# A change to a kernel

A Trainium2 kernel in raw Bass. Each change is traced through the code before it is run; then its result is given, and at the end why.

## The inputs

The reference program's inputs, by name, type and shape:

~~~text
L0_attn_x: float32 [8, 1024, 128]
L0_attn_cos: float32 [256, 128]
L0_attn_sin: float32 [256, 128]
L0_attn_Wq: float32 [128, 1024]
L0_attn_Wk: float32 [128, 3072]
L0_attn_Wv: float32 [128, 3072]
L0_attn_Wb: float32 [128, 24]
L0_attn_Wa: float32 [128, 8]
L0_attn_A_log: float32 [8]
L0_attn_dt_bias: float32 [8]
L0_attn_conv_q: float32 [1024, 4]
L0_attn_conv_k: float32 [3072, 4]
L0_attn_conv_v: float32 [3072, 4]
L0_attn_Wg: float32 [128, 1024]
L0_attn_rms_weight: float32 [128]
L0_attn_Wo: float32 [1024, 128]
L0_ffn_centroids: float32 [8, 128]
L0_ffn_Wp: float32 [128, 128]
L0_ffn_bp: float32 [128]
L0_ffn_W1: float32 [8, 128, 512]
L0_ffn_b1: float32 [8, 512]
L0_ffn_W2: float32 [8, 512, 128]
L0_ffn_b2: float32 [8, 128]
~~~

## The kernel

This version passes the check below. Parts that the changes do not touch are left out, as marked.

~~~python
from contextlib import ExitStack
import concourse.bass as bass
from concourse import mybir
ALU = mybir.AluOpType
ACT = mybir.ActivationFunctionType
AX = mybir.AxisListType
F32 = mybir.dt.float32
P = 128
NB, NT = 8, 1024
NHEAD = 8
NHH = 3
TAPS = 4
HALO = TAPS - 1
CT = 32
R = CT * NHH
NSC = NB * NT // P
CPS = P // CT
NCH = NSC * CPS
TILES = NHEAD * (1 + 2 * NHH)
BK = CT
NBK = R // BK
SLOTS = 14
assert SLOTS * CPS == TILES
LH = 4
STEPS = 8
INV_AT = {1: 0, 3: 1, 4: 2, 6: 3, 8: 4, 10: 5, 12: 6, 13: 7}
PIECE = min(512, NCH * NHEAD)
NPC = NCH * NHEAD // PIECE
PBANK, CLOSE = [0, 1], (19, 53)
# ... lines 30 to 32 left out
STAGES = ["W0", "H", "H1", "H2", "W1", "H", "H1", "H2"]
assert len(STAGES) == STEPS
EPS_L2 = 1e-6
EPS_RMS = 1e-5
EPS_LN = 1e-5
NE, FF = 8, 512
FC = NE * FF // P
FT = 512
FQ = FT // P
MAX_NORM = 0.95
def need(eng, sem, value):
    if isinstance(value, int) and value <= 0:
        return
    eng.wait_ge(sem, value)
def known(value, low, high):
    return not isinstance(value, int) or low <= value < high
def over(ap, shape, axis):
    return ap.unsqueeze(axis).broadcast_to(shape)
def tile_of(m):
    nv = NHH * NHEAD
    if m < nv:
        return "v", m % NHH, m // NHH
    m -= nv
    if m < nv:
        return "k", m % NHH, m // NHH
    return "q", 0, m - nv
# ... lines 59 to 63 left out
    after = (k[:, None] > tok[None, :]).astype(np.float32)
# ... lines 65 to 85 left out
C_ID, C_AFTER, C_UPTO, C_EARLY, C_FIRST = 0, P, 2 * P, 3 * P, 4 * P
C_MERGE = C_FIRST + BK
C_UNIT = C_MERGE + 2 * BK
C_PERM = C_UNIT + BK
C_SIGN = C_PERM + P
C_KEEP = C_SIGN + 1
C_LOWER = C_KEEP + NSC
C_ALL = C_LOWER + NE * NE
def attention_part(nc, x, Wq, Wk, Wv, Wb, Wa, A_log, dt_bias, conv_q, conv_k, conv_v, Wg, rms_weight, Wo,
                   consts, x1):
    ctx = ExitStack()
    with ctx:
        def sb(name, shape):
            return ctx.enter_context(nc.sbuf_tensor(name, shape, F32))
        def pb(name, shape):
            return ctx.enter_context(nc.psum_tensor(name, shape, F32))
        def sem(name):
            return ctx.enter_context(nc.semaphore(name))
        def sems(name, n=2):
            return [sem(f"{name}{k}") for k in range(n)]
        xf = x.rearrange("b t d -> (b t) d")
        exd = nc.dram_tensor("exd", (NCH * NHEAD, CT * CT), F32, kind="Internal").ap()
        C = sb("C", [P, C_ALL])
        ident = C[:, C_ID:C_ID + P]
        after = C[R:P, C_AFTER:C_AFTER + R]
# ... lines 111 to 117 left out
        WQ = sb("WQ", [P, NHEAD, P])
        WK = sb("WK", [P, NHH * NHEAD, P])
        WV = sb("WV", [P, NHH * NHEAD, P])
        WG = sb("WG", [P, NHEAD * P])
        WO = sb("WO", [P, NHEAD, P])
        CWQ = sb("CWQ", [P, NHEAD, TAPS])
        CWK = sb("CWK", [P, NHH * NHEAD, TAPS])
        CWV = sb("CWV", [P, NHH * NHEAD, TAPS])
# ... lines 126 to 129 left out
        BETA = sb("BETA", [P, NCH, NHEAD])
        TAIL = sb("TAIL", [P, NCH, NHEAD])
        HEADD = sb("HEADD", [P, NCH, NHEAD])
        WHOLE = sb("WHOLE", [P, NCH, NHEAD])
        G = TAIL
        pctx = ExitStack()
        with pctx:
            def psb(name, shape):
                return pctx.enter_context(nc.sbuf_tensor(name, shape, F32))
            XL = psb("XL", [P, 2, 4, P])
            XLT = psb("XLT", [P, 2, 4 * P])
            RAW = psb("RAW", [P, 2, 16, CT])
            WALL = psb("WALL", [P, 4, CT])
            AEXP = psb("AEXP", [P, NHEAD])
            DTB = psb("DTB", [P, NHEAD])
            Y = psb("Y", [P, NCH, NHEAD])
            U_ = psb("U_", [P, NCH, NHEAD])
            Z = psb("Z", [P, NCH, NHEAD])
            Z2 = psb("Z2", [P, NCH, NHEAD])
            SPAN = psb("SPAN", [P, CT, CT])
            EXS = psb("EXS", [P, 2, CT * CT])
            NEX = NCH * NHEAD // P
            PXT = pctx.enter_context(nc.psum_tensor("PXT", [P, 2, 512], F32))
            PRW = pctx.enter_context(nc.psum_tensor("PRW", [P, 2, 512], F32))
            PTB = pctx.enter_context(nc.psum_tensor("PTB", [P, 2, 512], F32))
# ... lines 155 to 161 left out
            NLOAD = NB * NT // 512
            flat = lambda t: t[:, :, :].rearrange("p a b -> p (a b)")
            NW = 19
            with nc.Block() as block:
# ... lines 166 to 196 left out
                def _(pool):
                    pool.memset(WALL[:, :, :], 0.0).then_inc(wz, 1)
                    pool.memset(ones[:, :], 1.0).then_inc(wz, 1)
                    pool.memset(half4[:, :], 0.5).then_inc(wz, 1)
                    pool.memset(mhalf[:, :], -0.5).then_inc(wz, 1)
                    pool.wait_ge(w_in, 16 * NW)
                    pool.wait_ge(wz, 4)
                    pool.tensor_tensor(SPAN[R:P], over(C[R:P, C_AFTER + R:C_AFTER + P], [CT, CT, CT], 2),
                                       over(upto[:, R:P], [CT, CT, CT], 1), ALU.mult).then_inc(span_sb, 1)
                @block.tensor
                def _(pe):
# ... lines 208 to 233 left out
                    for w in range(NEX):
                        for f in range(2):
                            k = 4 * NPC + 2 * w + f
                            pe.wait_ge(tab_sb, k - 1)
                            pe.matmul(PTB[:, f], flat(G)[R:P, P * w:P * w + P],
                                      SPAN[R:P, CT // 2 * f:CT // 2 * f + CT // 2].rearrange("p a b -> p (a b)"), start=True, stop=True).then_inc(tab_ps, 1)
                @block.scalar
                def _(act):
                    act.wait_ge(w_in, 16 * NW)
                    act.activation(AEXP[:, :], AEXP[:, :], ACT.Exp).then_inc(ta, 1)
                    with act.Fori(0, NLOAD // 2) as t:
                        for b in range(2):
                            n = 2 * t + b
                            act.wait_ge(xlt_ps, n + 1)
                            act.activation(XLT[:, b], PXT[:, b], ACT.Copy).then_inc(xlt_sb, 1)
                            act.wait_ge(raw_sb, n + 1)
                            act.activation(BETA[:, bass.ds(n * 16, 16), :], RAW[:, b, :, 0:NHEAD], ACT.Tanh, scale=0.5).then_inc(bt_sb, 1)
                    act.wait_ge(tv, 1)
                    act.activation(flat(U_), flat(U_), ACT.Exp, scale=-1.0).then_inc(ta, 1)
# ... lines 253 to 257 left out
                    for k in range(3 * NPC, 4 * NPC):
                        act.wait_ge(tab_ps, k + 1)
                        act.activation(flat(BETA)[:, PIECE * (k - 3 * NPC):PIECE * (k - 3 * NPC) + PIECE], PTB[:, k % 2, 0:PIECE], ACT.Copy).then_inc(tab_sb, 1)
                    for w in range(NEX):
                        need(act, ex_out[w % 2], 16 * (w // 2))
# ... lines 263 to 266 left out
                def _(dve):
# ... lines 268 to 282 left out
                    dve.wait_ge(tv, 2)
                    dve.reciprocal(z, z2).then_inc(tv, 1)
                    dve.wait_ge(tv, 3)
                    dve.tensor_tensor(z, z, u, ALU.mult).then_inc(tv, 1)
# ... lines 287 to 304 left out
                    dve.wait_ge(bt_sb, NLOAD)
                    dve.tensor_scalar(flat(BETA), flat(BETA), 1.0, None, ALU.add).then_inc(prep, 1)
                    dve.tensor_scalar(WO[:, :, :], WO[:, :, :], rms[:, 0:1], None, ALU.mult)
                    dve.wait_ge(prep, 5)
                    dve.wait_ge(tab_sb, 4 * NPC)
                    dve.tensor_scalar(flat(HEADD), flat(HEADD), sign, None, ALU.mult)
                    dve.tensor_tensor(flat(TAIL)[0:R], flat(TAIL)[0:R], flat(BETA)[0:R], ALU.mult).then_inc(prep, 1)
                    dve.wait_ge(prep, 6)
        XR = sb("XR", [P, 2, P])
        XRES = sb("XRES", [P, 2, P])
        XT = sb("XT", [P, 2, HALO + P])
        KQ = sb("KQ", [P, 2, NHEAD, CPS, P])
        VT = sb("VT", [P, 2, NHEAD, CPS, R])
        RING = 7
        CY = sb("CY", [P, RING, P])
        SSR = sb("SSR", [P, CPS, NHEAD])
        SSE = sb("SSE", [P, NHEAD])
        QSE = sb("QSE", [P, CPS, 2])
        RT = sb("RT", [P, NHEAD])
        R2 = sb("R2", [P, NHEAD])
        S1 = sb("S1", [P, NHEAD])
        KDS = sb("KDS", [P, NHEAD])
        EX = sb("EX", [R, 2, NHEAD, CT])
        E2 = sb("E2", [R, NHEAD, CT])
        EM = sb("EM", [P, NHEAD, P])
        U = sb("U", [R, 2, NHEAD, R])
        UQ = sb("UQ", [P, CPS, NHEAD, CT])
        KD = sb("KD", [R, CPS, NHEAD, P])
        VP = sb("VP", [P, 2, NHEAD, P])
# ... lines 334 to 336 left out
        XB = sb("XB", [R, NHEAD, BK])
        X3 = sb("X3", [R, NHEAD, 2 * BK])
        WB = sb("WB", [R, NHEAD, BK])
        UM = sb("UM", [R, 2, NHEAD, BK])
        T0 = sb("T0", [R, NHEAD, BK])
        T1 = sb("T1", [R, NHEAD, BK])
        GA = sb("GA", [R, NHEAD, 2 * BK])
        YF = sb("YF", [R, NHEAD, R])
        BZ = sb("BZ", [P, NHEAD, P])
        S = sb("S", [P, NHEAD, P])
        GSIL = sb("GSIL", [P, CPS, 2, P])
        OSB = sb("OSB", [P, CPS, 2, P])
        SSO = sb("SSO", [P, NHEAD])
        FA = sb("FA", [P, NHEAD])
        FB = sb("FB", [P, NHEAD])
        OG = sb("OG", [P, CPS, 2, P])
        OGT = sb("OGT", [P, NHEAD, P])
        YL = sb("YL", [P, P])
        ST = sb("ST", [P, 6])
        MV = sb("MV", [P, 2])
        RS = sb("RS", [P, 1])
        X1 = sb("X1", [P, 2, P])
        spare = sb("spare", [P, 1])
        PP = pb("PP", [P, 3, 512])
        PI = pb("PI", [P, 512])
        PB = pb("PB", [P, 512])
        PA = pb("PA", [P, LH, P])
        PK = pb("PK", [P, NHEAD, P])
        inv = PI[0:R, 0:NHEAD * BK].rearrange("p (h c) -> p h c", h=NHEAD)
        join = PB[0:R, :].rearrange("p (h c) -> p h c", h=NHEAD)
        quad = PB[:, :].rearrange("p (h c) -> p h c", h=4)
        ptile = lambda m: PP[:, PBANK[m], 0:HALO + P]
        row_bank = lambda l, h: (PA, PK)[l][0:R, h % LH]
        lanes = [slice(0, 4), slice(4, 8)]
        heads = [range(0, 4), range(4, 8)]
        e_in = sems("e_in")
        ready, begun = sem("ready"), sem("begun")
        qse_sb, um0_sb, um1_sb = sem("qse_sb"), sem("um0_sb"), sem("um1_sb")
        xr_in, xres_in, x1_out = sems("xr_in"), sems("xres_in"), sems("x1_out")
        xt_ps, xt_sb, proj_ps, tap0_sb, taps_sb, kqv_sb = (sem(n) for n in (
            "xt_ps", "xt_sb", "proj_ps", "tap0_sb", "taps_sb", "kqv_sb"))
        kr_ps, ssr_sb, sse_sb, r2_sb, rt_sb, s1_sb, kds_sb, e2_sb, em_sb, kd_sb, kk_ps, u_sb = (
            sem(n) for n in ("kr_ps", "ssr_sb", "sse_sb", "r2_sb", "rt_sb", "s1_sb", "kds_sb",
                             "e2_sb", "em_sb", "kd_sb", "kk_ps", "u_sb"))
        vr_ps, vp_sb, seed_sb, y1_sb, x1t_sb, x2t_sb, x3t_sb, inv_ps, inv_sb, diag_sb, join_ps, join_sb = (
            sem(n) for n in ("vr_ps", "vp_sb", "seed_sb", "y1_sb", "x1t_sb", "x2t_sb", "x3t_sb", "inv_ps", "inv_sb",
                             "diag_sb", "join_ps", "join_sb"))
        ks_ps, b_sb, z_ps, z_sb, o_ps, o_sb, s_ps, s_sb = (sem(n) for n in (
            "ks_ps", "b_sb", "z_ps", "z_sb", "o_ps", "ao_sb", "s_ps", "s_sb"))
        gate_ps, gsil_sb, sso_sb, fa_sb, fb_sb, og_sb, ogt_ps, ogt_sb, wo_ps, y_sb, st_sb, mv_sb, rs_sb, x1_sb = (
            sem(n) for n in ("gate_ps", "gsil_sb", "sso_sb", "fa_sb", "fb_sb", "og_sb", "ogt_ps", "ogt_sb",
                             "wo_ps", "y_sb", "st_sb", "mv_sb", "rs_sb", "x1_sb"))
        READY = 9 + CPS * NHEAD
        def all_steps(eng, program):
            for i in range(2):
                for c in range(CPS):
                    program(i, i, c)
            with eng.Fori(1, NSC // 2) as t:
                for half in range(2):
                    for c in range(CPS):
                        program(2 * t + half, half, c)
            for i in range(NSC, NSC + 2):
                for c in range(CPS):
                    program(i, i % 2, c)
        def lagged(i, half, m):
            return (i - 1, 1 - half, m + TILES) if m < 0 else (i, half, m)
        def taps_of(m):
            kind, hh, h = tile_of(m)
            return {"q": CWQ[:, h], "k": CWK[:, hh * NHEAD + h], "v": CWV[:, hh * NHEAD + h]}[kind]
        def stage_bufs(k):
            base = (Y1, Y2)[k // 4]
            return {"W0": (base, None, None), "W1": (base, None, None), "H": (base, base, T0), "H1": (base, T0, T1),
                    "H2": (base, T1, (Y2, Y3)[k // 4])}[STAGES[k]]
        def when(i, c):
            n = 4 * i + c
            ahead, prep, invn, run = n, n - 4, n - 5, n - 6
            return ahead, prep, invn, run, *(known(w, 0, NCH) for w in (ahead, prep, invn, run))
        with nc.Block() as block:
            @block.sync
            def _(sp):
                def rows(i):
                    return xf[bass.ds(i * P, P)] if not isinstance(i, int) else xf[i * P:(i + 1) * P]
                def out_rows(i):
                    return x1[bass.ds(i * P, P)] if not isinstance(i, int) else x1[i * P:(i + 1) * P]
                def program(i, half, c):
                    w = 4 * i + c - 3
                    if known(w, 0, NCH):
                        need(sp, e2_sb, 2 * (w - 1))
                        rows_of = exd[bass.ds(w * NHEAD, NHEAD)] if not isinstance(w, int) else exd[w * NHEAD:(w + 1) * NHEAD]
                        for s in range(NHH):
                            sp.dma_start(EX[s:R:NHH, (c + 1) % 2], rows_of.rearrange("h (j t) -> j h t", j=CT)).then_inc(e_in[(c + 1) % 2], 16)
                    if c == 0 and known(i + 1, 1, NSC):
                        need(sp, xt_ps, i)
                        sp.dma_start(XR[:, 1 - half], rows((i + 1) % NSC)).then_inc(xr_in[1 - half], 16)
                    if c == 1 and known(i - 2, 0, NSC):
                        need(sp, y_sb, i - 2)
                        sp.dma_start(XRES[:, half], rows(i - 2)).then_inc(xres_in[half], 16)
                    if c == 3 and known(i - 2, 0, NSC):
                        sp.wait_ge(x1_sb, i - 1)
                        sp.dma_start(out_rows(i - 2), X1[:, half]).then_inc(x1_out[half], 16)
# ... lines 437 to 441 left out
            def _(pe):
                def transpose_x(i, half):
                    pe.wait_ge(xr_in[half], 16 * ((i + 2 - half) // 2) if isinstance(i, int) else 8 * (i + 2 - half))
                    pe.transpose(PB[:, 0:P], XR[:, half], ident).then_inc(xt_ps, 1)
                def project(i, half, m):
                    kind, hh, h = tile_of(m)
                    T = TILES * i + m
                    if m == 0:
                        pe.wait_ge(xt_sb, 2 * i + 2)
                    need(pe, taps_sb, 3 * (T - 1) if m in CLOSE else 3 * (T - 2))
                    w = {"q": WQ[:, h], "k": WK[:, hh * NHEAD + h], "v": WV[:, hh * NHEAD + h]}[kind]
                    pe.matmul(ptile(m), w, XT[:, half], start=True, stop=True).then_inc(proj_ps, 1)
# ... lines 454 to 473 left out
                def old_state(l, run, rs, rc):
                    need(pe, s_sb, 2 * run - 1 + l)
                    if l == 0:
                        if isinstance(run, int):
                            need(pe, o_sb, run)
                        need(pe, vp_sb, min(2 * run + 3, 2 * NCH) if isinstance(run, int) else 2 * run + 3)
                    else:
                        pe.wait_ge(b_sb, 2 * run + 1)
                    for h in heads[l]:
                        mm = pe.matmul(PA[:, h % LH], KQ[:, rs, h, rc], S[:, h], start=True, stop=True)
                    mm.then_inc(ks_ps, 1)
                def rows_k(l, i, c, sc, prep, run):
                    pe.wait_ge(kqv_sb, TILES * i - (LH if l == 0 and c == 0 else 0))
                    need(pe, u_sb, 2 * prep - 1 + l)
                    need(pe, s_sb, 2 * run - 1 + l)
                    if l == 0:
                        need(pe, vp_sb, 2 * prep)
                    for h in heads[l]:
                        mm = pe.transpose(PK[:, h], KQ[:, sc, h, c], ident)
                    mm.then_inc(kr_ps, 1)
                def gram(l, c, sc, prep):
                    pe.wait_ge(kd_sb, 2 * prep + l + 1)
                    for h in heads[l]:
                        kq = KQ[:, sc, h, c]
                        mm = pe.matmul(PK[0:R, h], kq[:, 0:R], kq, start=True, stop=True)
                    mm.then_inc(kk_ps, 1)
                def solve(l, run, prep, do_prep):
                    pe.wait_ge(join_sb, 3 * run + 3)
                    pe.wait_ge(b_sb, 2 * run + 2)
                    if l == 1:
                        if do_prep:
                            pe.wait_ge(u_sb, 2 * prep + 1)
                        need(pe, s_sb, 2 * run - 1)
                    for h in heads[l]:
                        mm = pe.matmul(row_bank(l, h), YF[:, h], BZ[0:R, h], start=True, stop=True)
                    mm.then_inc(z_ps, 1)
                def read_out(run, rc):
                    pe.wait_ge(z_sb, 2 * run + 2)
                    for h in range(NHEAD):
                        g, j = h // LH, h % LH
                        mm = pe.matmul(PA[CT * j:CT * j + CT, g], UQ[:, rc, h], BZ[:, h], start=True, stop=True)
                    mm.then_inc(o_ps, 1)
                def new_state(l, run, rc, prep, do_prep):
                    if do_prep:
                        pe.wait_ge(u_sb, 2 * prep + l + 1)
                    pe.wait_ge(z_sb, 2 * run + 2)
                    for h in heads[l]:
                        mm = pe.matmul(PK[:, h], KD[:, rc, h], BZ[0:R, h], start=True, stop=True)
                    mm.then_inc(s_ps, 1)
                def rows_v(l, c, sc, prep, run, do_run):
                    if l == 0:
                        if do_run:
                            pe.wait_ge(o_sb, run + 1)
                        need(pe, vp_sb, 2 * prep - 1)
                    else:
                        pe.wait_ge(u_sb, 2 * prep + 1)
                        if do_run:
                            pe.wait_ge(s_sb, 2 * run + 1)
                    for h in heads[l]:
                        mm = pe.transpose(row_bank(l, h), VT[:, sc, h, c], ident)
                    mm.then_inc(vr_ps, 1)
                def side_bank_free(i, c, run, do_run):
                    if c == 3 and known(i - 2, 0, NSC):
                        pe.wait_ge(y_sb, i - 1)
                    if c == 0 and known(i - 2, 0, NSC):
                        pe.wait_ge(gsil_sb, 2 * (i - 1))
                    if c == 0 and known(i, 1, NSC + 1):
                        pe.wait_ge(xt_sb, 2 * i + 2)
                    need(pe, join_sb, min(3 * run, 3 * NCH) if isinstance(run, int) else 3 * run)
                def program(i, half, c):
# ... lines 544 to 550 left out
                    for k in range(SLOTS):
# ... lines 552 to 567 left out
                        if k == 4 and do_run:
                            pe.wait_ge(join_sb, 3 * run + 1)
                            pe.sem_inc(begun, 1)
                            hi = slice(2 * BK, R)
                            for h in range(NHEAD):
                                mm = pe.matmul(join[BK:2 * BK, h, 0:BK], GA[hi, h, BK:2 * BK], Y3[hi, h], start=True, stop=True)
                            mm.then_inc(join_ps, 1)
                        if k == 6 and do_run:
                            pe.wait_ge(join_sb, 3 * run + 2)
                            pe.wait_ge(diag_sb, NBK * (run + 1))
                            for h in range(NHEAD):
                                mm = pe.matmul(join[0:BK, h], GA[:, h, 0:BK], YF[:, h, BK:R], start=True, stop=True)
                            mm.then_inc(join_ps, 1)
                        if k in (7, 9) and do_prep:
                            gram(k // 9, c, sc, prep)
                        if k in (8, 9) and do_run:
                            solve(k - 8, run, prep, do_prep)
                        if k == 11 and do_run:
                            read_out(run, rc)
                        if k in (10, 11) and do_run:
                            new_state(k - 10, run, rc, prep, do_prep)
# ... lines 589 to 602 left out
                        if k in (8, 10) and gate_now:
                            l = (k - 8) // 2
                            if l == 0:
                                if do_run:
                                    pe.wait_ge(join_sb, 3 * run + 3)
                                if known(i - 2, 0, NSC):
                                    pe.wait_ge(y_sb, i - 1)
# ... lines 610 to 622 left out
                        if k == 12 and next_x:
                            if gate_now:
                                pe.wait_ge(gsil_sb, 2 * i)
                            transpose_x(i + 1, 1 - half)
                pe.wait_ge(ready, READY)
                transpose_x(0, 0)
                all_steps(pe, program)
            @block.scalar
            def _(act):
                def program(i, half, c):
# ... lines 633 to 636 left out
                    for k in range(SLOTS):
                        if do_inv and k in INV_AT and INV_AT[k] in (0, 4):
                            act.wait_ge(inv_ps, STEPS * invn + INV_AT[k] + 1)
                            act.activation(WB[:, :, :], inv, ACT.Copy).then_inc(inv_sb, 1)
                        if known(i, 0, NSC):
                            m = SLOTS * c + k
                            T = TILES * i + m
                            act.wait_ge(proj_ps, T + 1)
                            need(act, kqv_sb, T - RING + 1)
                            act.activation(CY[:, m % RING], ptile(m)[:, 0:P], ACT.Copy, scale=taps_of(m)[:, 0:1]).then_inc(tap0_sb, 1)
                        if k in (1, 3) and do_prep:
                            l = k // 2
                            act.wait_ge(kr_ps, 2 * prep + l + 1)
                            need(act, qse_sb, i - 1)
                            for h in heads[l]:
                                op = act.activation(EM[:, h], PK[:, h], ACT.Square, accum_out=SSR[:, c, h:h + 1])
                            op.then_inc(ssr_sb, 1)
                        if k in (0, 1) and out_now:
                            need(act, o_sb, run)
# ... lines 656 to 660 left out
                        if k == 2 and do_run:
                            act.wait_ge(join_ps, 3 * run + 1)
                            act.activation(GA[BK:2 * BK, :, 0:BK], join[BK:2 * BK, :, 0:BK], ACT.Copy, scale=-1.0)
                            act.activation(GA[2 * BK:R], join[2 * BK:R], ACT.Copy, scale=-1.0).then_inc(join_sb, 1)
                        if k == 4 and do_run:
                            act.wait_ge(join_ps, 3 * run + 2)
                            need(act, z_ps, 2 * run)
                            act.activation(YF[BK:2 * BK, :, 2 * BK:R], join[BK:2 * BK, :, 0:BK], ACT.Copy).then_inc(join_sb, 1)
                        if k in (5, 7) and do_prep:
                            l = k // 7
                            act.wait_ge(kds_sb, 2 * prep + l + 1)
                            need(act, s_ps, 2 * (prep - 4) + l + 1)
                            for h in heads[l]:
                                op = act.activation(KD[:, c, h], PK[0:R, h], ACT.Copy, scale=KDS[0:R, h:h + 1])
                            op.then_inc(kd_sb, 1)
                        if k == 6 and do_run:
                            act.wait_ge(join_ps, 3 * run + 3)
                            act.activation(YF[0:BK, :, BK:R], join[0:BK], ACT.Copy).then_inc(join_sb, 1)
                        if k in (8, 9) and do_run:
                            l = k - 8
                            act.wait_ge(z_ps, 2 * run + l + 1)
                            act.activation(BZ[0:R, lanes[l]], (PA[0:R, :], PK[0:R, 0:LH])[l], ACT.Copy).then_inc(z_sb, 1)
                        if k == 11 and do_run:
                            act.wait_ge(o_ps, run + 1)
                            if rc == 0:
                                need(act, og_sb, 2 * (i - 1))
                            act.activation(OSB[:, rc], PA[:, 0:2], ACT.Copy).then_inc(o_sb, 1)
                        if k in (8, 10) and out_now:
                            q, l = i - 2, (k - 8) // 2
                            act.wait_ge(ogt_ps, 2 * q + l + 1)
                            act.wait_ge(sso_sb, 2 * q + 2)
                            to = OGT[:, :, 2 * CT * l:2 * CT * l + 2 * CT].rearrange("p h (c t) -> p c h t", c=2)
                            act.activation(to, PB[:, :].rearrange("p (c h t) -> p c h t", c=2, h=NHEAD), ACT.Copy).then_inc(ogt_sb, 1)
                        if k in (8, 10) and gate_now:
                            q, l = i - 1, (k - 8) // 2
                            act.wait_ge(gate_ps, 2 * q + l + 1)
                            need(act, og_sb, 2 * q)
                            act.activation(GSIL[:, 2 * l:2 * l + 2], PB[:, :].rearrange("p (c g d) -> p c g d", c=2, g=2), ACT.Silu).then_inc(gsil_sb, 1)
                        if k in (12, 13) and do_prep:
                            l = k - 12
                            act.wait_ge(vr_ps, 2 * prep + l + 1)
                            act.wait_ge(rt_sb, prep + 1)
                            need(act, b_sb, 2 * (prep - 2) + l + 1)
                            for h in heads[l]:
# ... lines 705 to 707 left out
                        if known(j, 0, NSC):
                            T = TILES * j + m
# ... lines 710 to 713 left out
                            to = {"v": VT[:, jh, h, :, hh:R:NHH], "k": KQ[:, jh, h, :, hh:R:NHH], "q": KQ[:, jh, h, :, R:P]}[kind]
                            act.activation(to, CY[:, m % RING].rearrange("p (c t) -> p c t", c=CPS), ACT.Silu).then_inc(kqv_sb, 1)
                act.wait_ge(ready, READY)
                all_steps(act, program)
            @block.vector
            def _(dve):
                def tap(j, m, s):
                    T = TILES * j + m
                    dve.wait_ge(tap0_sb, T + 1)
                    need(dve, taps_sb, 3 * T + s - 1)
                    dve.scalar_tensor_tensor(CY[:, m % RING], ptile(m)[:, s:s + P], taps_of(m)[:, s:s + 1], CY[:, m % RING],
                                             ALU.mult, ALU.add).then_inc(taps_sb, 1)
                def inv_out(w, k):
                    dve.wait_ge(inv_ps, STEPS * w + k + 1)
                    base, _, to = stage_bufs(k)
                    if k == 7:
                        need(dve, diag_sb, NBK * w)
                        need(dve, join_ps, 3 * w - 1)
                    dve.tensor_tensor(to[:, :, :], base[:, :, :], inv, ALU.subtract).then_inc(inv_sb, 1)
                def flip(to, of):
                    return dve.transpose(to[:, :, :].rearrange("p h c -> p (h c)"), of[:, :, :].rearrange("p h c -> p (h c)"))
                def add_state(l, run, part, parts):
                    if part == 0:
                        dve.wait_ge(s_ps, 2 * run + l + 1)
                    for h in heads[l][LH // parts * part:LH // parts * (part + 1)]:
                        op = dve.scalar_tensor_tensor(S[:, h], S[:, h], WHOLE[:, run, h:h + 1], PK[:, h], ALU.mult, ALU.add)
                    if part == parts - 1:
                        op.then_inc(s_sb, 1)
                def group(i, half, c, k, part):
# ... lines 743 to 753 left out
                    if do_inv and INV_AT.get(k) == 7 and part == 1:
                        dve.wait_ge(inv_sb, STEPS * invn + 8)
                        need(dve, join_ps, 3 * (invn - 1) + 1)
                        for b in range(2):
                            r = slice(BK * b, BK * b + BK)
                            op = dve.transpose(X3[r, :, r], Y3[r, :, :])
                        op.then_inc(x3t_sb, 1)
                    if k in (0, 1) and known(run - 1, 0, NCH):
                        add_state(1, run - 1, 2 * k + part, 4)
                    if k in (3, 5) and do_prep and part == 0:
                        l = k // 5
                        dve.wait_ge(ssr_sb, 2 * prep + l + 1)
                        need(dve, rt_sb, prep)
                        dve.tensor_scalar(SSE[:, lanes[l]], SSR[:, c, lanes[l]], EPS_L2, None, ALU.add).then_inc(sse_sb, 1)
                    if k in (3, 5) and do_prep and part == 1:
                        l = k // 5
                        dve.wait_ge(sse_sb, 2 * prep + l + 1)
                        need(dve, kds_sb, 2 * prep - 1 + l)
                        dve.reciprocal(R2[0:R, lanes[l]], SSE[0:R, lanes[l]]).then_inc(r2_sb, 1)
                    if k == 10 and c == 3 and do_prep and part == 1:
                        dve.wait_ge(ssr_sb, 2 * prep + 2)
                        for j in range(LH):
                            op = dve.tensor_scalar(QSE[CT * j:CT * j + CT], SSR[R:P, :, j:NHEAD:LH], EPS_L2, None, ALU.add)
                        op.then_inc(qse_sb, 1)
                    if k in (2, 5) and do_run:
                        l = k // 5
                        if part == 0:
                            dve.wait_ge(ks_ps, 2 * run + l + 1)
# ... lines 782 to 804 left out
                    if k in (7, 9) and do_prep:
# ... lines 806 to 810 left out
                        else:
                            dve.tensor_tensor(UQ[0:R, c, lanes[l]], PK[0:R, lanes[l], R:P], EM[0:R, lanes[l], R:P], ALU.mult).then_inc(u_sb, 1)
                    if k == 11 and do_run:
                        add_state(0, run, part, 2)
                    if k == 13 and out_now and part == 1:
                        q = i - 2
                        dve.wait_ge(wo_ps, q + 1)
                        dve.wait_ge(xres_in[half], 8 * (q + 2 - half) if not isinstance(q, int) else 16 * ((q + 2) // 2))
                        dve.tensor_tensor(YL[:, :], PB[:, 0:P], XRES[:, half], ALU.add).then_inc(y_sb, 1)
                    if k == 0 and norm_now and part == 0:
                        dve.wait_ge(y_sb, i - 1)
# ... lines 822 to 839 left out
                def program(i, half, c):
                    ahead, prep, invn, run, do_ahead, do_prep, do_inv, do_run = when(i, c)
                    rc, par = (c - 2) % 4, c % 2
                    out_now = c == 2 and known(i - 2, 0, NSC)
                    gate_now = c == 3 and known(i - 1, 0, NSC)
                    next_x = c == 3 and known(i + 1, 1, NSC)
                    for k in range(SLOTS):
                        j, jh, m = lagged(i, half, SLOTS * c + k - 1)
                        taps = known(j, 0, NSC)
                        if taps:
                            tap(j, m, 1)
                        group(i, half, c, k, 0)
                        if taps:
                            tap(j, m, 2)
                        group(i, half, c, k, 1)
                        if taps:
                            tap(j, m, 3)
                def x_in(i, half):
                    dve.wait_ge(xt_ps, i + 1)
                    dve.tensor_copy(XT[:, half, HALO:], PB[:, 0:P]).then_inc(xt_sb, 1)
                    dve.tensor_scalar(XT[:, half, 0:HALO], XT[:, 1 - half, P:], C[:, bass.ds(C_KEEP + i % NSC, 1)],
                                      None, ALU.mult).then_inc(xt_sb, 1)
                dve.memset(XT[:, :, :], 0.0).then_inc(ready, 1)
                dve.memset(S[:, :, :], 0.0).then_inc(ready, 1)
                dve.memset(YF[:, :, :], 0.0).then_inc(ready, 1)
                dve.memset(GA[:, :, :], 0.0).then_inc(ready, 1)
                dve.memset(VP[R:P, 0], 0.0).then_inc(ready, 1)
                dve.memset(VP[R:P, 1], 0.0).then_inc(ready, 1)
                dve.memset(X3[:, :, :], 0.0).then_inc(ready, 1)
                dve.memset(KDS[:, :], 0.0).then_inc(ready, 1)
                dve.memset(RT[:, :], 0.0).then_inc(ready, 1)
                for b in range(CPS):
                    for h in range(NHEAD):
                        dve.tensor_copy(UQ[R:P, b, h], ident[R:P, R:P]).then_inc(ready, 1)
                dve.wait_ge(ready, READY)
                x_in(0, 0)
                all_steps(dve, program)
            @block.gpsimd
            def _(pool):
                def program(i, half, c):
                    ahead, prep, invn, run, do_ahead, do_prep, do_inv, do_run = when(i, c)
                    par = c % 2
                    if do_run:
                        pool.wait_ge(inv_sb, STEPS * (run + 1))
                        need(pool, z_ps, 2 * run)
                        for b in range(NBK):
                            r = slice(BK * b, BK * b + BK)
                            pool.tensor_tensor(YF[r, :, r], Y3[r, :, :], over(ones[r, 0:BK], [BK, NHEAD, BK], 1), ALU.mult).then_inc(diag_sb, 1)
                            pool.wait_ge(diag_sb, NBK * run + b + 1)
                    if c == 3 and known(i - 2, 0, NSC):
                        pool.wait_ge(mv_sb, 2 * (i - 1))
                        need(pool, x1_sb, i - 2)
                        pool.tensor_tensor(RS[:, :], MV[:, 1:2], mhalf[:, 0:1], ALU.pow).then_inc(rs_sb, 1)
                    if c == 2 and known(i - 2, 0, NSC):
                        pool.wait_ge(fa_sb, 2 * (i - 1))
                        need(pool, og_sb, 2 * (i - 2))
                        pool.tensor_tensor(FB[:, :], FA[:, :], mhalf[:, :], ALU.pow).then_inc(fb_sb, 1)
                    if do_prep:
                        for l in range(2):
                            hs = lanes[l]
                            pool.wait_ge(r2_sb, 2 * prep + l + 1)
                            pool.tensor_tensor(S1[0:R, hs], R2[0:R, hs], BETA[0:R, prep, hs], ALU.mult).then_inc(s1_sb, 1)
                            need(pool, kd_sb, 2 * prep - 1 + l)
                            pool.tensor_tensor(KDS[0:R, hs], R2[0:R, hs], TAIL[0:R, prep, hs], ALU.mult).then_inc(kds_sb, 1)
                            pool.wait_ge(e_in[c % 2], 48 * (2 * (i - 1) + c // 2 + 1))
                            pool.wait_ge(s1_sb, 2 * prep + l + 1)
                            pool.tensor_tensor(E2[:, hs], EX[:, c % 2, hs], over(S1[0:R, hs], [R, LH, CT], 2), ALU.mult).then_inc(e2_sb, 1)
                            pool.wait_ge(e2_sb, 2 * prep + l + 1)
                            need(pool, u_sb, 2 * prep - 1 + l)
                            pool.tensor_tensor(EM[0:R, hs, 0:R].rearrange("p h (t s) -> p h t s", s=NHH), over(E2[:, hs], [R, LH, CT, NHH], 3),
                                               over(earlier[:, 0:R].rearrange("p (t s) -> p t s", s=NHH), [R, LH, CT, NHH], 1), ALU.mult)
                            pool.tensor_tensor(EM[0:R, hs, R:P], E2[:, hs], over(earlier[:, R:P], [R, LH, CT], 1), ALU.mult).then_inc(em_sb, 1)
                        need(pool, vp_sb, 2 * prep)
                        pool.wait_ge(sse_sb, 2 * prep + 2)
                        pool.tensor_tensor(RT[:, :], SSE[:, :], half4[:, :], ALU.pow).then_inc(rt_sb, 1)
                        pool.wait_ge(u_sb, 2 * prep + 2)
                        pool.wait_ge(rt_sb, prep + 1)
                        need(pool, inv_sb, STEPS * (prep - 1) + 4)
                        need(pool, x1t_sb, prep)
                        for b in range(NBK):
                            r = slice(BK * b, BK * b + BK)
                            pool.tensor_tensor(Y1[r, :, :], U[r, par, :, r], over(first[r, :], [BK, NHEAD, BK], 1), ALU.mult).then_inc(seed_sb, 1)
                            pool.wait_ge(seed_sb, NBK * prep + b + 1)
                        pool.tensor_tensor(Y1[:, :, :], Y1[:, :, :], over(unit, [R, NHEAD, BK], 1), ALU.add).then_inc(y1_sb, 1)
                        for lv, made in ((0, um0_sb), (1, um1_sb)):
                            need(pool, inv_ps, STEPS * (prep - 1) + 4 * lv + 1)
                            for b in range(NBK):
                                r = slice(BK * b, BK * b + BK)
                                pool.tensor_tensor(UM[r, lv], U[r, par, :, r], over(merge[lv][r, :], [BK, NHEAD, BK], 1), ALU.mult).then_inc(made, 1)
                                pool.wait_ge(made, NBK * prep + b + 1)
                pool.wait_ge(ready, READY)
                all_steps(pool, program)
def ffn_part(nc, x1, cent, Wp, bp, W1, b1, W2, b2, consts, out):
    ctx = ExitStack()
    with ctx:
        def sb(name, shape):
            return ctx.enter_context(nc.sbuf_tensor(name, shape, F32))
        def pb(name, shape):
            return ctx.enter_context(nc.psum_tensor(name, shape, F32))
        def sem(name):
            return ctx.enter_context(nc.semaphore(name))
        of = out.rearrange("b t d -> (b t) d")
        NI = NB * NT // FT
        C = sb("Cf", [P, C_ALL])
# ... lines 944 to 949 left out
        WP = sb("WP", [P, P])
        BP = sb("BP", [P, 1])
        CEN = sb("CEN", [NE, P])
        CSQ = sb("CSQ", [NE, P])
        cs = sb("cs", [NE, 4])
        CT_ = sb("CT_", [P, NE])
        CTQ = sb("CTQ", [P, NE])
        CNS = sb("CNS", [P, 2, NE])
# ... lines 958 to 960 left out
        XI = sb("XI", [P, 2, FQ, P])
        XIT = sb("XIT", [P, 2, FT])
        XH = sb("XH", [P, FT])
# ... lines 964 to 966 left out
        CMP = sb("CMP", [P, FQ, NE, NE])
        CM2 = sb("CM2", [P, FQ, NE, NE])
        COMB = sb("COMB", [P, 2, FQ, NE])
        CBT = sb("CBT", [NE, FT])
        ACC = sb("ACC", [P, 2, FQ, P])
        HS = sb("HS", [P, 3, FT])
        ST = sb("STf", [P, FQ, 6])
        MV = sb("MVf", [P, FQ, 2])
        VE = sb("VE", [P, FQ])
        RS = sb("RSf", [P, FQ])
        spare = sb("sparef", [P, 1])
        OUT = sb("OUT", [P, 2, FQ, P])
        PT = pb("PT", [P, 512])
        PR = pb("PR", [P, 512])
        PQ = pb("PQ", [P, FQ, 16])
        PC = pb("PC", [P, 512])
        PH = pb("PH", [P, 2, 512])
        PY = pb("PY", [P, 2, 512])
# ... lines 985 to 990 left out
        NWF = 8
        ROUTE = 31
        PR_READY = 18
        LNS = 9
        with nc.Block() as block:
# ... lines 996 to 1005 left out
                def load(u, b):
                    sp.dma_start(XI[:, b], x1[bass.ds(u * FT, FT)].rearrange("(q p) d -> p q d", p=P)).then_inc(x_in[b], 16)
                def step(t, b, more):
                    u = 2 * t + b
                    if more:
                        sp.wait_ge(xt_ps, u) if not isinstance(u, int) or u > 0 else None
                        sp.wait_ge(acc_sb, (NE + 1) * u - NE) if not isinstance(u, int) or u > 0 else None
                        load(u + 1, 1 - b)
                    sp.wait_ge(o_sb, u + 1)
                    sp.dma_start(of[bass.ds(u * FT, FT)].rearrange("(q p) d -> p q d", p=P), OUT[:, b]).then_inc(o_out[b], 16)
# ... lines 1016 to 1026 left out
            def _(pe):
# ... lines 1028 to 1033 left out
                def h_mm(u, b, f):
                    F = FC * u + f
                    need(pe, h_sb, F - 1)
                    pe.matmul(PH[:, f % 2], W1S[:, f // 4, (f % 4) * P:(f % 4 + 1) * P], XIT[:, b], start=True, stop=True).then_inc(h_ps, 1)
                def y_mm(u, f):
                    F = FC * u + f
                    e = f // 4
                    pe.wait_ge(h_sb, F + 1)
                    if f % 4 == 0:
                        need(pe, acc_sb, (NE + 1) * u + e if e >= 2 else (NE + 1) * u - 1 + e)
                    for q in range(FQ):
                        mm = pe.matmul(PY[:, e % 2, q * P:(q + 1) * P], HS[:, hs_slot(f), q * P:(q + 1) * P], W2S[:, f],
                                       start=(f % 4 == 0 and q == 0), stop=(f % 4 == 3), skip_group_check=True)
                    mm.then_inc(y_ps, 1)
                def tokens_in(u, b, t):
                    pe.wait_ge(x_in[b], 16 * (t + 1))
                    need(pe, xt_sb, u)
                    for q in range(FQ):
                        mm = pe.transpose(PT[:, q * P:(q + 1) * P], XI[:, b, q], ident)
                    mm.then_inc(xt_ps, 1)
                def hyper(u, b):
                    pe.wait_ge(xt_sb, u + 1)
                    pe.matmul(PR[:, :], WP[:, :], XIT[:, b], start=True, stop=True).then_inc(xh_ps, 1)
                def dots(u):
                    pe.wait_ge(xh2_sb, u + 1)
                    need(pe, dots_sb, 2 * u)
                    for q in range(FQ):
                        pe.matmul(PQ[:, q, 0:NE], XH[:, q * P:(q + 1) * P], CT_[:, :], start=True, stop=True)
                        mm = pe.matmul(PQ[:, q, NE:NE + 1], XH2[:, q * P:(q + 1) * P], onesf[:, 0:1], start=True, stop=True)
                    mm.then_inc(dots_ps, 1)
# ... lines 1064 to 1102 left out
            def _(act):
                act.wait_ge(w_in, 16 * NWF)
                act.activation(CSQ[:, :], CEN[:, :], ACT.Square, accum_out=cs[:, 0:1]).then_inc(cen, 1)
                def gelu(u, f):
                    F = FC * u + f
                    act.wait_ge(h_ps, F + 1)
                    need(act, y_ps, F - 1)
                    act.activation(HS[:, hs_slot(f)], PH[:, f % 2], ACT.Gelu, bias=B1S[:, f:f + 1]).then_inc(h_sb, 1)
                def hyper(u):
                    act.wait_ge(xh_ps, u + 1)
                    need(act, dots_ps, u)
                    act.activation(XH[:, :], PR[:, :], ACT.Identity, bias=BP[:, 0:1]).then_inc(xh_sb, 1)
                    act.activation(XH2[:, :], PR[:, :], ACT.Square, bias=BP[:, 0:1]).then_inc(xh2_sb, 1)
                def step(t, b, more):
                    u = 2 * t + b
                    for f in range(FC):
                        gelu(u, f)
                        if more and f == 13:
                            hyper(u + 1)
# ... lines 1122 to 1138 left out
                def roots(u):
                    pool.wait_ge(dots_sb, 2 * u + 2)
                    pool.tensor_tensor(r1["nrm"][:, :], r1["sc2"][:, :], hf[:, 0:FQ], ALU.pow).then_inc(pow_sb, 1)
                    pool.wait_ge(rt, ROUTE * (u + 1) + PR_READY)
                    pool.tensor_tensor(flat(r8["sq"]), flat(r8["pr"]), hf[:, :], ALU.pow).then_inc(pow_sb, 1)
                def spread(u):
                    pool.wait_ge(ln, LNS * (u + 1))
                    pool.tensor_tensor(RS[:, :], VE[:, :], mh[:, :], ALU.pow).then_inc(rs_sb, 1)
# ... lines 1147 to 1172 left out
                def experts_out(u, b, e):
                    dve.wait_ge(y_ps, FC * u + 4 * (e + 1))
                    for q in range(FQ):
                        op = dve.scalar_tensor_tensor(ACC[:, b, q], PY[:, e % 2, q * P:(q + 1) * P], COMB[:, b, q, e:e + 1],
                                                      ACC[:, b, q], ALU.mult, ALU.add)
                    op.then_inc(acc_sb, 1)
                def tokens_in(u, b):
                    dve.wait_ge(xt_ps, u + 1)
                    need(dve, h_ps, FC * (u - 1))
                    dve.tensor_copy(XIT[:, b], PT[:, :]).then_inc(xt_sb, 1)
# ... lines 1183 to 1222 left out
                def then(u, n, op):
                    op.then_inc(rt, 1)
                    dve.wait_ge(rt, ROUTE * (u + 1) + n)
# ... lines 1226 to 1240 left out
                def argument(u):
                    then(u, 11, dve.tensor_tensor(v8("den"), c8(1), w1("omx"), ALU.mult))
                    then(u, 12, dve.tensor_scalar(v8("den"), v8("den"), 1e-7, None, ALU.add))
                    then(u, 13, dve.reciprocal(v8("rd"), v8("den")))
                    then(u, 14, dve.tensor_scalar(v8("d"), v8("d"), 0.0, 2.0, ALU.max, ALU.mult))
                    then(u, 15, dve.tensor_tensor(v8("rd"), v8("rd"), v8("d"), ALU.mult))
                    then(u, 16, dve.tensor_scalar(v8("arg"), v8("rd"), 1.0, 1.0 + 1e-7, ALU.add, ALU.max))
                    then(u, 17, dve.tensor_scalar(v8("am"), v8("arg"), -1.0, None, ALU.add))
                    then(u, 18, dve.scalar_tensor_tensor(v8("pr"), v8("arg"), 1.0, v8("am"), ALU.add, ALU.mult))
                def ranks(u):
                    near = over(v8("arg"), [P, FQ, NE, NE], 2)
                    own = over(v8("arg"), [P, FQ, NE, NE], 3)
                    then(u, 19, dve.tensor_tensor(CMP[:, :, :, :], near, own, ALU.is_equal))
                    then(u, 20, dve.tensor_tensor(CMP[:, :, :, :].rearrange("p q a b -> p q (a b)"), CMP[:, :, :, :].rearrange("p q a b -> p q (a b)"),
                                                  over(lower, [P, FQ, NE * NE], 1), ALU.mult))
                    then(u, 21, dve.tensor_tensor(CM2[:, :, :, :], near, own, ALU.is_lt))
                    then(u, 22, dve.tensor_tensor(CMP[:, :, :, :], CMP[:, :, :, :], CM2[:, :, :, :], ALU.add))
                    then(u, 23, dve.tensor_reduce(v8("rank"), CMP[:, :, :, :], AX.X, ALU.add))
                    then(u, 24, dve.tensor_scalar(v8("sel"), v8("rank"), 2.0, None, ALU.is_lt))
                def weights(u, b):
                    dve.wait_ge(pow_sb, 2 * u + 2)
                    then(u, 25, dve.tensor_tensor(v8("f"), v8("arg"), v8("sq"), ALU.add))
                    then(u, 26, dve.tensor_reduce(v1("fm"), v8("f"), AX.X, ALU.min))
                    then(u, 27, dve.reciprocal(v8("rf"), v8("f")))
                    then(u, 28, dve.tensor_tensor(v8("rr"), v8("rf"), w1("fm"), ALU.mult))
                    then(u, 29, dve.tensor_tensor(v8("w"), v8("rr"), v8("sel"), ALU.mult))
                    then(u, 30, dve.tensor_reduce(v1("sm"), v8("w"), AX.X, ALU.add))
                    then(u, 31, dve.reciprocal(v1("rs"), v1("sm")))
                    need(dve, ct_ps, u - 1)
                    dve.tensor_tensor(COMB[:, b], v8("w"), w1("rs"), ALU.mult).then_inc(comb_sb, 1)
# ... lines 1271 to 1282 left out
def hs_slot(f):
    return f % 2
_INS = ['L0_attn_x', 'L0_attn_Wq', 'L0_attn_Wk', 'L0_attn_Wv', 'L0_attn_Wb', 'L0_attn_Wa', 'L0_attn_A_log',
        'L0_attn_dt_bias', 'L0_attn_conv_q', 'L0_attn_conv_k', 'L0_attn_conv_v', 'L0_attn_Wg', 'L0_attn_rms_weight',
        'L0_attn_Wo', 'L0_ffn_centroids', 'L0_ffn_Wp', 'L0_ffn_bp', 'L0_ffn_W1', 'L0_ffn_b1', 'L0_ffn_W2', 'L0_ffn_b2']
def kernel(**inputs):
# ... lines 1289 to 1293 left out
    for name in _INS:
        a = np.ascontiguousarray(inputs[name])
        arrays[f"in_{name}"] = a
        args.append(nc.dram_tensor(f"in_{name}", a.shape, mybir.dt.from_np(a.dtype), kind="ExternalInput").ap())
    a = attn_consts()
    arrays["in_consts"] = a
    consts = nc.dram_tensor("in_consts", a.shape, F32, kind="ExternalInput").ap()
    x1 = nc.dram_tensor("x1", (NB * NT, P), F32, kind="Internal").ap()
    out = nc.dram_tensor("out_0", (NB, NT, P), F32, kind="ExternalOutput").ap()
# ... lines 1303 to 1307 left out
~~~

## The check

Each version is built for the chip and then run in the instruction-level simulator with its race detector on. The run must end, and the outputs must be finite and agree with the reference within bounds. A version can fail by a data race, a semaphore race, a deadlock, NaN or inf, wrong values, a read of memory that it has not written, or a refusal by the build. The simulator fills memory that was never written with NaN and refuses most reads of bytes that still belong to an earlier tile. The race detector takes semaphore waits and drains, with what follows from them, as order. Queue order serves between TensorE's matmuls and transposes, except in the row-tile case below; on another engine it does not order a compute instruction's write after an earlier compute instruction's read, whatever the distance. It also counts as data races, when nothing orders them, two engines on one PSUM bank and 32-partition quadrant, reads included; two matmuls from different row tiles of one tiling mode into one bank and quadrant; and two Pool instructions in which different Q7 cores both read or both write the same 16 partitions, the cores being counted from each operand's start partition. A wait on an engine's compute instruction covers its earlier compute instructions. Most reads of SBUF or PSUM bytes last written under another tensor's name are refused, padding included.

## Change 1, to the kernel above

~~~diff
--- before.py
+++ after.py
@@ -321,7 +321,7 @@
         SSE = sb("SSE", [P, NHEAD])
         QSE = sb("QSE", [P, CPS, 2])
         RT = sb("RT", [P, NHEAD])
-        R2 = sb("R2", [P, NHEAD])
+        epsl2 = sb("epsl2", [P, LH])
         S1 = sb("S1", [P, NHEAD])
         KDS = sb("KDS", [P, NHEAD])
         EX = sb("EX", [R, 2, NHEAD, CT])
@@ -364,6 +364,7 @@
         PK = pb("PK", [P, NHEAD, P])
         inv = PI[0:R, 0:NHEAD * BK].rearrange("p (h c) -> p h c", h=NHEAD)
         join = PB[0:R, :].rearrange("p (h c) -> p h c", h=NHEAD)
+        corner = PB[:, 0:4 * BK].rearrange("p (g c) -> p g c", g=2)
         quad = PB[:, :].rearrange("p (h c) -> p h c", h=4)
         ptile = lambda m: PP[:, PBANK[m], 0:HALO + P]
         row_bank = lambda l, h: (PA, PK)[l][0:R, h % LH]
@@ -386,7 +387,7 @@
         gate_ps, gsil_sb, sso_sb, fa_sb, fb_sb, og_sb, ogt_ps, ogt_sb, wo_ps, y_sb, st_sb, mv_sb, rs_sb, x1_sb = (
             sem(n) for n in ("gate_ps", "gsil_sb", "sso_sb", "fa_sb", "fb_sb", "og_sb", "ogt_ps", "ogt_sb",
                              "wo_ps", "y_sb", "st_sb", "mv_sb", "rs_sb", "x1_sb"))
-        READY = 9 + CPS * NHEAD
+        READY = 10 + CPS * NHEAD
         def all_steps(eng, program):
             for i in range(2):
                 for c in range(CPS):
@@ -576,7 +577,8 @@
                             pe.wait_ge(join_sb, 3 * run + 2)
                             pe.wait_ge(diag_sb, NBK * (run + 1))
                             for h in range(NHEAD):
-                                mm = pe.matmul(join[0:BK, h], GA[:, h, 0:BK], YF[:, h, BK:R], start=True, stop=True)
+                                j = h % LH
+                                mm = pe.matmul(corner[CT * j:CT * j + CT, h // LH], GA[:, h, 0:BK], YF[:, h, BK:R], start=True, stop=True)
                             mm.then_inc(join_ps, 1)
                         if k in (7, 9) and do_prep:
                             gram(k // 9, c, sc, prep)
@@ -675,7 +677,9 @@
                             op.then_inc(kd_sb, 1)
                         if k == 6 and do_run:
                             act.wait_ge(join_ps, 3 * run + 3)
-                            act.activation(YF[0:BK, :, BK:R], join[0:BK], ACT.Copy).then_inc(join_sb, 1)
+                            for j in range(LH):
+                                op = act.activation(YF[0:BK, j:NHEAD:LH, BK:R], corner[CT * j:CT * j + CT], ACT.Copy)
+                            op.then_inc(join_sb, 1)
                         if k in (8, 9) and do_run:
                             l = k - 8
                             act.wait_ge(z_ps, 2 * run + l + 1)
@@ -760,16 +764,6 @@
                         op.then_inc(x3t_sb, 1)
                     if k in (0, 1) and known(run - 1, 0, NCH):
                         add_state(1, run - 1, 2 * k + part, 4)
-                    if k in (3, 5) and do_prep and part == 0:
-                        l = k // 5
-                        dve.wait_ge(ssr_sb, 2 * prep + l + 1)
-                        need(dve, rt_sb, prep)
-                        dve.tensor_scalar(SSE[:, lanes[l]], SSR[:, c, lanes[l]], EPS_L2, None, ALU.add).then_inc(sse_sb, 1)
-                    if k in (3, 5) and do_prep and part == 1:
-                        l = k // 5
-                        dve.wait_ge(sse_sb, 2 * prep + l + 1)
-                        need(dve, kds_sb, 2 * prep - 1 + l)
-                        dve.reciprocal(R2[0:R, lanes[l]], SSE[0:R, lanes[l]]).then_inc(r2_sb, 1)
                     if k == 10 and c == 3 and do_prep and part == 1:
                         dve.wait_ge(ssr_sb, 2 * prep + 2)
                         for j in range(LH):
@@ -868,6 +862,7 @@
                 dve.memset(X3[:, :, :], 0.0).then_inc(ready, 1)
                 dve.memset(KDS[:, :], 0.0).then_inc(ready, 1)
                 dve.memset(RT[:, :], 0.0).then_inc(ready, 1)
+                dve.memset(epsl2[:, :], EPS_L2).then_inc(ready, 1)
                 for b in range(CPS):
                     for h in range(NHEAD):
                         dve.tensor_copy(UQ[R:P, b, h], ident[R:P, R:P]).then_inc(ready, 1)
@@ -897,10 +892,13 @@
                     if do_prep:
                         for l in range(2):
                             hs = lanes[l]
-                            pool.wait_ge(r2_sb, 2 * prep + l + 1)
-                            pool.tensor_tensor(S1[0:R, hs], R2[0:R, hs], BETA[0:R, prep, hs], ALU.mult).then_inc(s1_sb, 1)
+                            pool.wait_ge(ssr_sb, 2 * prep + l + 1)
+                            need(pool, rt_sb, prep)
+                            pool.tensor_tensor(SSE[:, hs], SSR[:, c, hs], epsl2[:, :], ALU.add).then_inc(sse_sb, 1)
+                            pool.wait_ge(sse_sb, 2 * prep + l + 1)
+                            pool.tensor_tensor(S1[0:R, hs], BETA[0:R, prep, hs], SSE[0:R, hs], ALU.divide).then_inc(s1_sb, 1)
                             need(pool, kd_sb, 2 * prep - 1 + l)
-                            pool.tensor_tensor(KDS[0:R, hs], R2[0:R, hs], TAIL[0:R, prep, hs], ALU.mult).then_inc(kds_sb, 1)
+                            pool.tensor_tensor(KDS[0:R, hs], TAIL[0:R, prep, hs], SSE[0:R, hs], ALU.divide).then_inc(kds_sb, 1)
                             pool.wait_ge(e_in[c % 2], 48 * (2 * (i - 1) + c // 2 + 1))
                             pool.wait_ge(s1_sb, 2 * prep + l + 1)
                             pool.tensor_tensor(E2[:, hs], EX[:, c % 2, hs], over(S1[0:R, hs], [R, LH, CT], 2), ALU.mult).then_inc(e2_sb, 1)
~~~

### Trace

1. Hunks in order.
 - `R2` [P,8] becomes `epsl2` [P,4] in SBUF.
 - New view `corner` = PB[:, 0:128] as [128, 2, 64].
 - `READY` goes from 9+32 to 10+32.
 - PE k==6: the third join group writes `corner[CT*j:CT*j+CT, h//LH]` instead of `join[0:BK, h]`.
 - ACT k==6: four copies from corner quadrants into `YF[0:BK, j:NHEAD:LH, BK:R]`, with one `join_sb` increment.
 - DVE: both k in (3, 5) blocks (SSE, R2) are removed, with their waits on ssr_sb, rt_sb, sse_sb and kds_sb.
 - DVE: one memset of `epsl2`, incrementing `ready`.
 - Pool: SSE is now computed there; S1 and KDS divide by SSE; sse_sb is now incremented by Pool.

2. `ready` count. The memsets are XT, S, YF, GA, VP twice, X3, KDS and RT, which is nine; `epsl2` makes ten. UQ copies are 4*8 = 32. Total 42 = READY. Pool executes `pool.wait_ge(ready, READY)` before its program, so epsl2 is written under its own name before the first add. `epsl2` is 16 bytes per partition smaller than `R2`.

3. Corner shapes. lhsT `GA[:, h, 0:BK]` is K=96, M=32; rhs `YF[:, h, BK:R]` is N=64. h=0 goes to partitions 0:32, columns 0:64; h=3 to 96:128, columns 0:64; h=4 to 0:32, columns 64:128; h=7 to 96:128, columns 64:128. The output start partition 96 is a legal column tile, and `read_out` also writes at CT*j. The ACT copy for j=3 reads [32, 2, 64] and writes heads 3 and 7, columns 32:96 of YF, which is [32, 2, 64]; g=0 is head 3 and g=1 is head 7. The mapping is the same on both sides.

4. Does the second `start=True` in a quadrant spoil the first? h=0 and h=4 share quadrant 0 of PB. The Trainium skill's PSUM page says such a matmul clears the written bits of the bank and quadrant, not the data. Nothing accumulates later into those columns, so head 0's result stays.

5. Do row tiles collide? The second group reads `GA[hi, ...]`, partitions 64:96, and writes quadrant 1; the third starts at partition 0 and now writes quadrant 1 too. Between them stands `pe.wait_ge(join_sb, 3 * run + 2)`, incremented by the ACT copy that itself waited `join_ps, 3 * run + 2`. For run=0: the second group makes join_ps 2, ACT makes join_sb 2, and then the third group starts. Ordered, and the same wait covers ACT's reads of quadrants 0 to 2 for the first two groups.

6. Quadrant 3 of PB is new to the join. Its earlier users are the x transpose, gate, output transpose and Wo, which use all 128 partitions. Their readers are waited for in `side_bank_free`: y_sb i-1 at c==3, gsil_sb 2(i-1) at c==0, xt_sb 2i+2 at c==0. Each increment is on a read of the whole partition range (YL from `PB[:, 0:P]`, GSIL from `PB[:, :]`, XT from `PB[:, 0:P]`), so quadrant 3 is as free as quadrant 0. The call site and the output-transpose lines are left out. After the corner, gate waits `join_sb, 3 * run + 3`; that increment is on ACT's fourth copy, and a wait on it covers the three before.

7. YF consumers and writers. `solve` waits `join_sb, 3 * run + 3`, so all four copies are done. The copies wait `join_ps, 3 * run + 3`, after the PE reads of YF. Pool's diagonal writes are `YF[r, :, r]`; for r=0:32 these are columns 0:32, disjoint from 32:96. ACT reads start at partition 32j while writes start at 0, 32 partitions each; the Trainium skill states no rule against that shift on ScalarE, and the sub-range starts are quadrant boundaries.

8. Pool's new chain, prep=0, l=0: it waits ssr_sb 1; rt_sb 0 is skipped; SSE[:, 0:4] is written and sse_sb becomes 1; it waits sse_sb 1; S1 and KDS are divided. l=1: ssr_sb 2, sse_sb 2. Then RT waits sse_sb 2 and rt_sb becomes 1. prep=1: `need(pool, rt_sb, 1)` precedes the SSE overwrite and covers RT, S1, KDS and E2 of prep 0, including S1's write-after-read against E2. The same holds at a middle prep p and the last, NCH-1. Only Pool increments sse_sb, each time behind its own waits.

9. EM formerly depended on r2_sb to follow ACT's Square. Pool now waits ssr_sb directly; that increment is on the last Square of the lane, so the EM writes still follow it.

10. Could ACT overwrite SSR[:, c] for prep+4 while Pool still reads it for prep? Formerly `qse_sb`, a DVE increment behind DVE's read, covered this; now the reader is Pool. ACT itself waits `kds_sb, 2 * prep + l + 1` at k 5 and 7 of the same prep; the KDS instruction follows that lane's SSE add on Pool, and a wait on it covers earlier ones. prep 0: ACT has seen kds_sb 2 before prep 4 begins. The overwrite is ordered.

11. Removed DVE waits. QSE carries its own `ssr_sb, 2 * prep + 2`. What else leaned on rt_sb or kds_sb on DVE? Its next use of Pool output for prep is EM at k 7 and 9, whose wait lies in left-out lines; UQ's multiply reads EM, and em_sb of that prep comes later on Pool than KDS and the previous RT. ACT progress is still followed through `tap0_sb`. No printed reader of R2 or r2_sb remains; the hidden parts of group cannot be checked.

12. Cycles? Pool waits on ACT's Square (k 1, 3). Square needs kr_ps and qse_sb i-1; rows_k needs u_sb 2prep-1+l, s_sb 2run-1+l and vp_sb 2prep. For l=1, u_sb 2prep and s_sb 2run concern earlier chunks. None needs Pool work of the present prep. The DVE hop disappears: Pool's direct wait on ssr_sb replaces the path through DVE, so no cycle is added in that stretch.

13. Legality on Pool: all operands are in SBUF and start at partition 0, so core k stays on partitions 16k to 16k+15. `SSR[:, c, hs]`, `epsl2` and `SSE[:, hs]` are all [128, 4]. `ALU.divide` has BETA or TAIL as first input, giving beta/(ssq+eps) as before. SSE is at least 1e-6, so no inf arises. The Trainium skill does not say whether Pool takes divide; `ALU.pow` is already used there.

14. Weighing. No fault is found on the printed lines. The riskiest new access is Pool's read of SSR against ACT's later overwrite, closed by `act.wait_ge(kds_sb, 2 * prep + l + 1)`; next is the third group's write of quadrant 1 against ACT's read of it, closed by `pe.wait_ge(join_sb, 3 * run + 2)`. Residual doubt lies in divide on Pool and hidden readers. The forecast is a pass.

Verdict before the run: it passes the check (chance of passing: 85 in 100).

### Result

The version was refused by the build.

~~~text
AssertionError: tensor_tensor on nc.gpsimd: divide with in0 dt.float32, in1 dt.float32 and out dt.float32 has no Pool-engine datapath: with a floating-point out the Pool engine runs only pow, or add, subtract and mult on floating-point inputs (neuron-cc: NCC_IBIR766 "the Pool engine only supports pow/add/subtract/mult for float TensorTensor", or NCC_IXCG966 / NCC_IXCG083 when in0 is a 32- or 64-bit integer); use nc.vector.tensor_tensor
  line 872, in attention_part: @block.gpsimd
  line 929, in _: all_steps(pool, program)
  line 394, in all_steps: program(i, i, c)
  line 899, in program: pool.tensor_tensor(S1[0:R, hs], BETA[0:R, prep, hs], SSE[0:R, hs], ALU.divide).then_inc(s1_sb, 1)
~~~

## Trying a fix

The message refuses `divide` on `nc.gpsimd` with three float32 operands; with a floating-point output the Pool engine runs only pow, add, subtract and mult. Its line 899 is the new `S1` line of the change, reached through `all_steps` at line 929. The build stops at the first such instruction, and the `KDS` line two below it has the same `ALU.divide`, so it would be refused next. Step 14 left this only as residual doubt. A repair that keeps the work off the vector engine has to give beta/SSE and tail/SSE from the allowed operations. `mhalf` holds -0.5 and already serves as an exponent for the eight columns of `FA`. So `SSE` to the power -0.5, squared, is the reciprocal. `S1` can hold it until `KDS` has been made, which needs no new SBUF tile; each stage then needs its own wait, counted on the idle `r2_sb` and on `kds_sb`.

~~~diff
--- before.py
+++ after.py
@@ -897,7 +897,12 @@
                             pool.tensor_tensor(SSE[:, hs], SSR[:, c, hs], epsl2[:, :], ALU.add).then_inc(sse_sb, 1)
                             pool.wait_ge(sse_sb, 2 * prep + l + 1)
-                            pool.tensor_tensor(S1[0:R, hs], BETA[0:R, prep, hs], SSE[0:R, hs], ALU.divide).then_inc(s1_sb, 1)
+                            pool.tensor_tensor(S1[0:R, hs], SSE[0:R, hs], mhalf[0:R, hs], ALU.pow).then_inc(r2_sb, 1)
+                            pool.wait_ge(r2_sb, 4 * prep + 2 * l + 1)
+                            pool.tensor_tensor(S1[0:R, hs], S1[0:R, hs], S1[0:R, hs], ALU.mult).then_inc(r2_sb, 1)
+                            pool.wait_ge(r2_sb, 4 * prep + 2 * l + 2)
                             need(pool, kd_sb, 2 * prep - 1 + l)
-                            pool.tensor_tensor(KDS[0:R, hs], TAIL[0:R, prep, hs], SSE[0:R, hs], ALU.divide).then_inc(kds_sb, 1)
+                            pool.tensor_tensor(KDS[0:R, hs], S1[0:R, hs], TAIL[0:R, prep, hs], ALU.mult).then_inc(kds_sb, 1)
+                            pool.wait_ge(kds_sb, 2 * prep + l + 1)
+                            pool.tensor_tensor(S1[0:R, hs], S1[0:R, hs], BETA[0:R, prep, hs], ALU.mult).then_inc(s1_sb, 1)
                             pool.wait_ge(e_in[c % 2], 48 * (2 * (i - 1) + c // 2 + 1))
                             pool.wait_ge(s1_sb, 2 * prep + l + 1)
~~~

Only pow and mult remain, both allowed. `r2_sb` rises twice per lane, four times per `prep`, matching its two waits; `kds_sb` and `s1_sb` keep their totals. The `kds_sb` wait orders the last `S1` write behind the read for `KDS`, and `rt_sb` still orders the first behind the previous `E2`. The remaining risks are a hidden reader of `r2_sb`, and a fault in the corner copies or the moved `SSE` work that the build error hid. They look smaller than the case for a pass. Chance of passing: 82 in 100.

The patched version passed the check.

The patched version passed, so the patch cures the refusal for the check: both quotients are now made by operations that Pool takes. It was not run on a chip. `SSE` stays on Pool and `R2` stays out; each lane gains two Pool instructions and three waits, and the `BETA` product now follows the `kd_sb` wait. That `r2_sb` has no reader in left-out lines was likely, not shown. No printed place needs the same mend.

## Why change 1 failed

The rule that decides the case comes from the build's message: what Pool's `tensor_tensor` accepts depends on the ALU operation together with the dtypes, and a floating-point quotient is outside it. Before the change these lines kept within the rule: `dve.reciprocal` made the reciprocal on the Vector engine, and Pool only multiplied by it.

On a chip. The build refuses this version, so no program exists and nothing reaches a chip.

The trace in hindsight. Step 13 went wrong. It let `ALU.divide` stand because "`ALU.pow` is already used there", but one ALU operation on Pool says nothing of another.

The printed code carried a hint. Its printed Pool `tensor_tensor` lines use only `ALU.mult`, `ALU.add` and `ALU.pow`, while reciprocals are taken with `dve.reciprocal`, so `ALU.divide` was the one operation new to that engine. The hint does not prove a rule; the exact list is known from the message.

Step 14 named divide as residual doubt, yet ranked the `SSR` overwrite first and gave 85. The counts recheck: 10 + 32 = 42 for `READY`, and `epsl2` is 16 bytes per partition smaller than `R2`.

Two details were loose, without effect on the refusal. In step 5 the ACT copies for the first two join groups read `join[BK:2 * BK]` and `join[2 * BK:R]`, so quadrants 1 and 2 only. In step 6 the value `xt_sb` 2i+2 is reached by the `tensor_scalar` that reads `XT`, which covers the read of `PB` before it.

The patched version keeps both the `corner` layout of steps 3 to 7 and the `SSE` add on Pool of steps 8 to 12, and it passed. The check therefore found no fault in either, though the quotient lines that steps 8 to 10 ordered had by then become pow and mult with waits of their own.

To carry over. When a change moves arithmetic to Pool or alters its ALU operation, check that operation against what Pool accepts for the operand dtypes. For a floating-point `tensor_tensor` output the message allows pow, or add, subtract and mult on floating-point inputs, and not divide.
